# A change to a kernel

A Trainium2 kernel in raw Bass. Each change is traced through the code before it is run; then its result is given, and at the end why.

## The inputs

The reference program's inputs, by name, type and shape:

~~~text
x: float32 [8, 100, 512]
ctx_1024: float32 [8, 722, 512]
L0_attn_Wi: float32 [512, 512]
L0_attn_bi: float32 [512]
L0_attn_Wg: float32 [512, 512]
L0_attn_bg: float32 [512]
L0_attn_Wo: float32 [512, 512]
L0_attn_bo: float32 [512]
L0_xattn_gamma_media: float32 [512]
L0_xattn_beta_media: float32 [512]
L0_xattn_gamma_lat: float32 [512]
L0_xattn_beta_lat: float32 [512]
L0_xattn_Wq: float32 [512, 1024]
L0_xattn_bq: float32 [1024]
L0_xattn_Wkv: float32 [512, 2048]
L0_xattn_bkv: float32 [2048]
L0_xattn_Wo: float32 [1024, 512]
L0_xattn_bo: float32 [512]
L0_ffn_Wr: float32 [512, 8]
L0_ffn_br: float32 [8]
L0_ffn_W1: float32 [8, 512, 2048]
L0_ffn_W2: float32 [8, 2048, 512]
~~~

## The kernel

This version passes the check below. Parts that the changes do not touch are left out, as marked.

~~~python
from contextlib import ExitStack
import numpy as np
import concourse.bass as bass
from concourse import mybir
from concourse.alu_op_type import AluOpType as ALU
F32 = mybir.dt.float32
F32R = mybir.dt.float32r
I32 = mybir.dt.int32
ACT = mybir.ActivationFunctionType
AX = mybir.AxisListType.X
B, T, D = 8, 100, 512
MEDIA = 722
HEADS, DH = 8, 128
INNER = HEADS * DH
FFN, E = 2048, 8
P = 128
ND = D // P
NTOK = B * T
EPS = 1e-5
HALF = 4
HT = HALF * T
MC = -(-MEDIA // P)
KC = MC + 1
# ... lines 24 to 29 stand in the diff
RLAST = ROWS - (RT - 1) * P
GROUPS = [[0, 1], [2, 3], [4, 5, 6]]
GW = 2 * P + RLAST
TILE = 128
# ... lines 34 to 40 stand in the diff
def rows_of(tile):
    return RLAST if tile == RT - 1 else P
def segments(group):
    lo = group[0] * P
    hi = min(ROWS, (group[-1] + 1) * P)
    out = []
    while lo < hi:
        end = min(hi, (lo // T + 1) * T)
# ... lines 49 to 51 left out
class Chain:
    def __init__(self, eng, sem):
        self.eng, self.sem, self.n, self.turn, self.per = eng, sem, 0, None, 0
    def add(self, ins):
        ins.then_inc(self.sem, 1)
        self.n += 1
        return ins
    def join(self):
        v = self.n if self.turn is None else self.turn * self.per + self.n
        self.eng.wait_ge(self.sem, v)
# ... lines 62 to 66 left out
    def again(self):
        assert self.n - self.start == self.per, (self.n - self.start, self.per)
        self.n, self.turn = self.start, None
class Ring:
    def __init__(self, banks, read, begin):
        self.banks, self.read, self.begin, self.n, self.turn, self.per = banks, read, begin, 0, 0, 0
    def at(self, turn, per, first):
        assert per % 2 == 0
# ... lines 75 to 86 left out
class Memory:
    def __init__(self, nc):
        self.nc = nc
        self.at = -(-nc.sbuf_base // 64) * 64
        self.end = nc.sbuf_usable_end
        self.placed = []
    def __call__(self, name, shape, dtype=F32):
        size = int(np.prod(shape[1:])) * 4
        t = self.nc.alloc_sbuf_tensor_at(name, shape, dtype, offset=self.at)
        self.placed.append((t, self.at))
        self.at += -(-size // 64) * 64
        assert self.at <= self.end, (name, self.at, self.end)
        return t
    def over(self, other, name, shape, dtype=F32):
        at = [at for t, at in self.placed if t is other][0]
        return self.nc.alloc_sbuf_tensor_at(name, shape, dtype, offset=at)
def build(nc, a, out):
    mem = Memory(nc)
    ctx = ExitStack()
    def sem(name):
        return ctx.enter_context(nc.semaphore(name))
    bank = [ctx.enter_context(nc.psum_tensor(f"bank{k}", [P, 512], F32)) for k in range(8)]
    def dram(name, shape, dtype=F32):
        return nc.dram_tensor(name, shape, dtype, kind="Internal").ap()
    d_ln = dram("scr_latents", (B, T, D))
    d_x1 = dram("scr_x1", (B, T, D))
    d_q = dram("scr_q", (B, P, ROWS))
    d_c = dram("scr_c", (B, ROWS))
# ... lines 115 to 122 left out
    raw_at = mem.at
    raw = mem("raw", [P, KC, D])
    mvr = mem("mvr", [P, MC, 2])
    rsr = mem("rsr", [P, MC])
    brb = mem("brb", [P, E])
    rec = mem("rec", [P, B + 1, NREC])
    str_ = mem("str_", [P, MC, 6])
# ... lines 130 to 136 left out
    before = mem("before", [P, P])
    ones = mem("ones", [P, P])
    base = mem.at
    wk = mem("wk", [P, HEADS, D])
    wv = mem("wv", [P, ND, INNER])
    wo = mem("wo", [P, HEADS, D])
    base_b = mem.at
    xn_h = mem("xn_h", [P, KC, D], F32R)
# ... lines 145 to 152 stand in the diff
    zt = mem("zt", [P, ND, GW])
    qb = mem("qb", [P, ROWS])
    ot = mem("ot", [P, ROWS])
    x1b = mem("x1b", [P, D])
    x2b = mem("x2b", [P, D])
    x3b = mem("x3b", [P, D])
    x3t = mem("x3t", [P, ND, T])
    cqn = mem("cqn", [P, RT])
    cq = mem("cq", [P, RT])
    stx = mem("stx", [P, 6])
    rbuf = mem("rbuf", [P, NREC])
# ... lines 164 to 169 stand in the diff
    w3_h = [mem(f"w3_h{k}", [P, ND, D], F32R) for k in range(3)]
    w3_l = [mem.over(w3[k], f"w3_l{k}", [P, ND, D], F32R) for k in range(3)]
    crow = mem.over(w3_h[1], "crow", [P, HEADS, HALF, T])
    mem.at = base_b
    xin = mem("xin", [P, B, D])
    xh = mem("xh", [P, B, D])
    hs = mem("hs", [P, ND, NTOK])
# ... lines 177 to 183 left out
    mem.at -= HEADS * HALF * T * 4
# ... lines 185 to 198 left out
    mem.at = base
# ... lines 200 to 209 left out
    after = mem.at
    mem.at = raw_at
# ... lines 212 to 216 left out
    mem.at = after
# ... lines 218 to 242 left out
    s_x = [sem(f"s_xin{b}") for b in range(B)]
    s_w3 = [sem(f"s_w3_{k}") for k in range(3)]
    s_id, s_wk = sem("s_id"), sem("s_wk")
    s_wil = sem("s_wil")
    s_ca, s_wq, s_wb, s_cc, s_zout = sem("s_ca"), sem("s_wq"), sem("s_wb"), sem("s_cc"), sem("s_zout")
    s_dve, s_act, s_pool = sem("s_dve"), sem("s_act"), sem("s_pool")
    s_mva, s_rsa, s_xha, s_tpa, s_tea = sem("s_mva"), sem("s_rsa"), sem("s_xha"), sem("s_tpa"), sem("s_tea")
    s_wa, s_wah, s_wal, s_tha, s_hsh, s_hsl = (sem(n) for n in ("s_wa", "s_wah", "s_wal", "s_tha", "s_hsh", "s_hsl"))
    s_lnout, s_bqs, s_padq, s_padp = sem("s_lnout"), sem("s_bqs"), sem("s_padq"), sem("s_padp")
    s_ugp, s_ugs, s_hsc, s_xr = sem("s_ugp"), sem("s_ugs"), sem("s_hsc"), sem("s_xr")
    s_op, s_x1, s_lnr, s_x1r = sem("s_op"), sem("s_x1"), sem("s_lnr"), sem("s_x1r")
    s_tpl, s_tel, s_qp, s_qe, s_out_a = sem("s_tpl"), sem("s_tel"), sem("s_qp"), sem("s_qe"), sem("s_out_a")
    s_qout = [sem("s_qout0"), sem("s_qout1")]
    s_apart = sem("s_apart")
    s_rawz, s_lat = sem("s_rawz"), sem("s_lat")
    s_cp, s_ce, s_cout = sem("s_cp"), sem("s_ce"), sem("s_cout")
    s_raw, s_rawfree, s_mvr, s_rsr, s_apr, s_ln = (sem(n) for n in (
        "s_raw", "s_rawfree", "s_mvr", "s_rsr", "s_apr", "s_ln"))
    s_qb, s_qbfree, s_x1l, s_x1free, s_x2, s_x2out, s_cq, s_cqfree = (sem(n) for n in (
        "s_qb", "s_qbfree", "s_x1l", "s_x1free", "s_x2", "s_x2out", "s_cq", "s_cqfree"))
    s_tb, s_zb = sem("s_tb"), sem("s_zb")
# ... lines 264 to 269 stand in the diff
    s_w = [sem(f"s_w{k}") for k in range(4)]
    s_wh, s_wl, s_wl2, s_vused = sem("s_wh"), sem("s_wl"), sem("s_wl2"), sem("s_vused")
    s_gat, s_gfree, s_x3g, s_xtp, s_xth, s_xtl = (sem(n) for n in (
        "s_gat", "s_gfree", "s_x3g", "s_xtp", "s_xth", "s_xtl"))
    s_hp, s_gelu, s_htp, s_hth, s_htl, s_yp, s_yo, s_out, s_yofree = (sem(n) for n in (
        "s_hp", "s_gelu", "s_htp", "s_hth", "s_htl", "s_yp", "s_yo", "s_out", "s_yofree"))
    def bc(vec, n, parts=P):
# ... lines 277 to 291 left out
    TB0, HI0 = KC + 2, KC + 2 * ND + 2
    TB_USES = KC + 2 * RT + 1
    ZB_USES = 3 * (ND + 1) + 1
    HI_USES = KC + 2 * ND + 2 * RT
    qbank = [bank[2], bank[3], bank[0], bank[1]]
    s_pair = [(bank[0], bank[1]), (bank[2], bank[3])]
# ... lines 298 to 305 left out
            if chain:
                chain.leave(B - 1)
        body(B - 1, [e for e in plan if e[0][-1] != "+"])
    def steps(run, b, events):
        for what, k in events:
            if what[-1] == "+":
                run(b + 1, [(what[:-1], k)])
# ... lines 313 to 319 stand in the diff
    norms += [("A", 2), ("A", 3), ("B", 2), ("B", 3), ("C", 2), ("C", 3)]
    norms += [("H", b) for b in range(HALF, B)]
    obank = [bank[6], bank[7], bank[0], bank[1], bank[2], bank[3], bank[6], bank[7]]
    stds = [e for e in norms if e[0] in "AB"]
    slot_plan = [("M", 0), ("W", 0), ("M", 1), ("H", 0), ("W", 1), ("M", 2), ("H", 1), ("W", 2), ("O", 0), ("W", 3),
                 ("G", 1), ("M", 3), ("H", 2), ("W", 4), ("O", 1), ("X", 1), ("H", 3), ("W", 5), ("O", 2), ("W", 6),
                 ("O", 3), ("R", 0), ("K", 1), ("W", 7)]
# ... lines 327 to 330 left out
    def slots(eng, body, chain=None, per=0):
# ... lines 332 to 338 left out
        def expert(e):
            at = (lambda r: ctl[0:1, r, e:e + 1]) if isinstance(e, int) else (lambda r: ctl[0:1, r, bass.ds(e, 1)])
            n0 = eng.value_load(at(0), min_val=0, max_val=NSLOT - 2)
            n1 = eng.value_load(at(1), min_val=0, max_val=NSLOT - 2)
# ... lines 343 to 356 left out
    def split_products(pe, dest, pairs, start, stop):
        n = len(pairs)
        for k, ((lh, ll), (rh, rl)) in enumerate(pairs):
            pe.matmul(dest, lh, rh, start=start and k == 0, stop=False)
            pe.matmul(dest, lh, rl, start=False, stop=False)
            last = pe.matmul(dest, ll, rh, start=False, stop=stop and k == n - 1)
        return last
    with ctx:
        block = ctx.enter_context(nc.Block())
        @block.sync
        def _(sp):
            def load_queries(b):
                sp.dma_start(qb[:], d_q[b]).then_inc(s_qb, 16)
            def load_bias_rows(b):
                m = (RT - 1) * P
                sp.dma_start(cqn[:, 0:RT - 1], d_c[b, 0:m].rearrange("(i p) -> p i", p=P),
                             allow_slow_non_contiguous=True).then_inc(s_cq, 16)
                sp.dma_start(cqn[0:RLAST, RT - 1:RT], d_c[b, m:ROWS].rearrange("(p o) -> p o", o=1)).then_inc(s_cq, 16)
# ... lines 375 to 377 left out
                       (ab[:], a["ab"]), (bq[:], a["bq"]), (gl[:], bc(a["gl"], D)), (bl[:], bc(a["bl"], D)),
                       (box[:], bc(a["bo_x"], D)), (gm[:], bc(a["gm"], D)), (bm[:], bc(a["bm"], D)), (bk[:], a["bk"])]
            assert len(loads_a) - 2 == N_CA
            for dst, src in loads_a[:2]:
                sp.dma_start(dst, src).then_inc(s_id, 16)
            for k, name in enumerate(("WiT", "WgT", "WoT")):
                sp.dma_start(w3[k][:], a[name].rearrange("(c p) n -> p c n", p=P)).then_inc(s_w3[k], 16)
# ... lines 385 to 390 stand in the diff
                sp.dma_start(raw[0:MLAST, MC - 1, :], a["ctx"][b, (MC - 1) * P:MEDIA, :]).then_inc(s_raw, 16)
            sp.wait_ge(s_rawz, 1)
            load_context(0, 0)
            sp.dma_start(wq[:], a["Wq"].rearrange("(c p) n -> p c n", p=P)).then_inc(s_wq, 16)
            loads_c = [(desc[:], a["desc"]), (eid[:], a["eid"]), (tokv[0:T, :], a["tokv"]),
                       (before[:], a["before"]), (ones[:], a["ones"]), (ones8[:], a["ones"][:, 0:E]),
                       (inner[:], a["inner"]), (sizes[:], a["sizes"]),
                       (iota[:], a["iota"]), (brb[:], bc(a["br"], E)), (bv[:], a["bv"]),
                       (wr[:], a["Wr"].rearrange("(c p) e -> p c e", p=P))]
            for dst, src in loads_c:
                sp.dma_start(dst, src).then_inc(s_cc, 16)
            assert len(loads_c) == N_CC
            sp.wait_ge(s_op, B)
            sp.dma_start(wk[:], a["WkT"].rearrange("(h p) d -> p h d", p=P)).then_inc(s_wk, 16)
            for b in range(B):
# ... lines 406 to 412 stand in the diff
                    load_queries(0)
                for bb in range(HALF):
                    sp.dma_start(d_q[half * HALF + bb].rearrange("p (h t) -> p h t", h=HEADS), qa[:, :, bb, :]
                                 ).then_inc(s_qout[half], 16)
                sp.wait_ge(s_ce, HEADS * (half + 1))
                for bb in range(HALF):
                    b = half * HALF + bb
                    sp.dma_start(d_c[b:b + 1, :].rearrange("o (h t) -> o h t", h=HEADS), crow[0:1, :, bb, :]
                                 ).then_inc(s_cout, 16)
                if not half:
                    for b in range(B):
                        sp.wait_ge(s_x1r, b + 1)
                        sp.dma_start(d_x1[b], xin[0:T, b, :]).then_inc(s_out_a, 16)
# ... lines 426 to 430 left out
            sp.wait_ge(s_out_a, 16 * B)
            sp.dma_start(d_tok[NTOK:NTOK + 1, :], x2b[0:1, :]).then_inc(s_zout, 16)
            sp.dma_start(x1b[0:T, :], d_x1[0]).then_inc(s_x1l, 16)
            sp.wait_ge(s_zout, 16)
            sp.sem_inc(s_x2out, 16)
            def batch(b, events):
                more = ("T+", 0) in events
# ... lines 438 to 444 stand in the diff
                    load_bias_rows(b + 1)
                else:
                    sp.wait_ge(s_qbfree, B)
                    load_weights(0, 0, range(2))
                    sp.wait_ge(s_vused, 1)
                    load_weights(0, 0, range(2, 4))
                sp.wait_ge(s_x2, b + 1)
# ... lines 452 to 468 left out
        def _(pool):
            ch = Chain(pool, s_pool)
            pool.memset(raw[:], 0.0).then_inc(s_rawz, 1)
            def inv_std(dst, var, n, parts, made, at, done):
                pool.wait_ge(made, at)
# ... lines 474 to 481 left out
            def rows_std(turn):
                inv_std(rsr[:], mvr[:, :, 1], MC, P, s_mvr, turn + 1, s_rsr)
            def norm_rows(turn):
                for c in range(MC):
                    r = MLAST if c == MC - 1 else P
                    pool.wait_ge(s_apr, turn * MC + c + 1)
                    ch.add(pool.tensor_tensor(raw[0:r, c, :], raw[0:r, c, :], gm[0:r, :], ALU.mult))
                    ch.join()
                    ch.add(pool.tensor_tensor(raw[0:r, c, :], raw[0:r, c, :], bm[0:r, :], ALU.add))
# ... lines 491 to 494 left out
            def low_weight(k):
                pool.wait_ge(s_wah, k + 1)
                pool.tensor_tensor(weights_a(k, w3_l, wq_l), weights_a(k, w3, wq), weights_a(k, w3_h, wq_h).bitcast(F32),
                                   ALU.subtract).then_inc(s_wil, 1)
# ... lines 499 to 508 left out
            for n, (what, g) in enumerate(stds):
                k, bs = 1 + "AB".index(what), slice(2 * g, 2 * g + 2)
# ... lines 511 to 517 left out
                ch.add(pool.tensor_scalar(rsx[0:T, 1:2], rsx[0:T, 0:1], EPS, 0.0, ALU.add, ALU.add))
                ch.join()
                ch.add(pool.tensor_tensor(rbuf[0:T, 1:2], rsx[0:T, 1:2], phalf[0:T, 0:1], ALU.pow))
                ch.join()
                pool.sem_inc(s_rsx, 1)
            def run(b, events):
                for what, k in events:
                    if what == "R" and k == 0:
# ... lines 526 to 533 stand in the diff
                    elif what == "L" and k == 0:
                        rows_std(b)
                        norm_rows(b)
            run(0, first)
            batches(pool, lambda b, events: steps(run, b, events), ch, POOL_B)
            router_std(B)
            for q in range(2, 4):
                pool.wait_ge(s_wh, q + 1)
                pool.tensor_tensor(wsl[q][:], stage[q][:], wsh[q][:].bitcast(F32), ALU.subtract).then_inc(s_wl2, 1)
# ... lines 543 to 569 left out
        def _(pe):
# ... lines 571 to 578 left out
            for e in range(ND):
                for w in range(2):
                    pe.wait_ge((s_wil, s_wal)[w], 1)
                    for half in range(2):
# ... lines 583 to 586 left out
                        cols = slice(half * HT, (half + 1) * HT)
                        split_products(
                            pe, bank[n % 4][:, 0:HT],
                            [((w3_h[w][:, c, e * P:(e + 1) * P], w3_l[w][:, c, e * P:(e + 1) * P]),
                              (xa_h[:, c, cols], xa_l[:, c, cols])) for c in range(ND)], True, True).then_inc(s_ugp, 1)
                        n += 1
            pe.wait_ge(s_wil, 2)
            for b, chunks in ([(0, [0, 1, 2]), (1, [0, 1, 2]), (0, [3]), (1, [3])]
# ... lines 595 to 600 left out
                cols = slice(b * T, (b + 1) * T)
                last = split_products(pe, obank[b][0:T, :],
                                      [((hs_h[:, c, cols], hs_l[:, c, cols]), (w3_h[2][:, c, :], w3_l[2][:, c, :]))
# ... lines 604 to 607 left out
            def latents(half):
                for bb in range(HALF):
                    b = half * HALF + bb
# ... lines 611 to 618 left out
            for half in range(2):
                pe.wait_ge(s_tel, HALF * (half + 1))
                for h in range(HEADS):
                    n = half * HEADS + h
# ... lines 623 to 626 left out
                    cols = slice(half * HT, (half + 1) * HT)
                    split_products(
                        pe, bank[n % 4][:, 0:HT],
                        [((wq_h[:, c, h * P:(h + 1) * P], wq_l[:, c, h * P:(h + 1) * P]),
                          (xa_h[:, c, cols], xa_l[:, c, cols])) for c in range(ND)], True, True).then_inc(s_qp, 1)
                if not half:
                    latents(1)
                for h in range(HEADS):
                    n = half * HEADS + h
# ... lines 636 to 644 left out
            tb, zb = rings()
            for s in s_zread:
                pe.sem_inc(s, 1)
            def apart():
                pe.sem_inc(s_apart, 1)
            def run(b, events):
                for what, k in events:
# ... lines 652 to 658 stand in the diff
                        if r < P:
                            apart()
                        for c in range(ND):
                            last = pe.transpose(t[:, c * P:c * P + r], raw[0:r, k, c * P:(c + 1) * P], ident[0:r, 0:r])
                        last.then_inc(s_tb, 1)
                    elif what == "Q":
                        dc, hg = k // 2, k % 2
                        if k == 0:
                            pe.wait_ge(s_qb, b * 16 + 16)
                        if k >= 4:
                            pe.wait_ge(s_qread, b * 2 * ND + k - 3)
                        elif not isinstance(b, int) or b > 0:
                            pe.wait_ge(s_exp, b * RT - (k < 2))
                        for hh in range(4):
                            h = hg * 4 + hh
                            last = pe.matmul(qbank[k % 4][:, hh * T:(hh + 1) * T], wk[:, h, dc * P:(dc + 1) * P],
                                             qb[:, h * T:(h + 1) * T], start=True, stop=True)
                        last.then_inc(s_qp2, 1)
                    elif what == "S":
                        if k == 0:
                            tb.all_read(pe)
                            pe.wait_ge(s_qread, (b + 1) * 2 * ND)
                        elif k >= 2:
# ... lines 682 to 692 stand in the diff
                        pe.wait_ge(s_p, b * RT + k + 1)
                        r = rows_of(k)
                        for chunks in (range(0, 4), range(4, KC)):
                            tb.free(pe)
                            t, _, _ = tb.take()
                            if r < P:
                                apart()
                            for n, c in enumerate(chunks):
                                last = pe.transpose(t[:, n * P:n * P + r], pr[k % 3][0:r, c * P:(c + 1) * P],
                                                    ident[0:r, 0:r])
                            last.then_inc(s_tb, 1)
                    elif what == "Z":
                        g, dc = k
                        if k == (0, 0):
                            pe.wait_ge(s_xnl, b * KC + KC)
                        if dc == 0:
                            tb.all_read(pe)
# ... lines 710 to 720 stand in the diff
                        z, _, _ = zb.take()
                        for h, c0, c1 in segments(GROUPS[k]):
                            for dc in range(ND):
                                last = pe.matmul(z[:, c0 - lo:c1 - lo], wv[:, dc, h * P:(h + 1) * P],
                                                 zt[:, dc, c0 - lo:c1 - lo], start=dc == 0, stop=dc == ND - 1)
                        last.then_inc(s_zb, 1)
                    elif what == "Y":
# ... lines 728 to 732 left out
                        last.then_inc(s_zb, 1)
# ... lines 734 to 748 left out
            def batch(b, events):
                tb.at(b, TB_USES, TB0)
                zb.at(b, ZB_USES, 0)
# ... lines 752 to 772 left out
            def slot(n, e, last):
                for what, k in slot_plan:
                    if what == "X":
                        tokens(n + 1)
                    elif what == "M":
# ... lines 778 to 783 left out
                        split_products(
# ... lines 785 to 793 left out
                    elif what == "O":
# ... lines 795 to 799 left out
                        last = split_products(
# ... lines 801 to 807 left out
        def _(act):
            def high_weight(k):
                act.wait_ge((s_w3 + [s_wq, s_wq])[k], 16)
                act.copy(weights_a(k, w3_h, wq_h), weights_a(k, w3, wq)).then_inc(s_wah, 1)
            high_weight(0)
            high_weight(1)
            for b in range(B):
                act.wait_ge(s_tpa, b + 1)
                act.copy(xa_h[:, :, b * T:(b + 1) * T], bank[b][:, 0:ND * T].rearrange("p (c t) -> p c t", c=ND)
# ... lines 817 to 820 left out
            for e in range(ND):
                if e >= 2:
                    act.wait_ge(s_hsc, e - 1)
                for w, dst in enumerate((ug, gg)):
                    for half in range(2):
                        act.wait_ge(s_ugp, n + 1)
                        act.activation(dst[e % 2][:, half * HT:(half + 1) * HT], bank[n % 4][:, 0:HT],
                                       (ACT.Identity, ACT.Sigmoid)[w], bias=ab[:, w, e:e + 1]).then_inc(s_ugs, 1)
# ... lines 829 to 832 left out
                act.copy(hs_h[:, e, :], hs[:, e, :]).then_inc(s_hsh, 1)
# ... lines 834 to 837 left out
            def latents(half):
                for b in range(half * HALF, (half + 1) * HALF):
                    act.wait_ge(s_tpl, b + 1)
                    act.copy(xa_h[:, :, b * T:(b + 1) * T], tbank[b % 2][:, 0:ND * T].rearrange("p (c t) -> p c t", c=ND)
                             ).then_inc(s_tha, 1)
            latents(0)
            for half in range(2):
                for h in range(HEADS):
                    n = half * HEADS + h
                    act.wait_ge(s_qp, n + 1)
                    if half and not h:
                        act.wait_ge(s_qout[0], 16 * HALF)
                        act.wait_ge(s_cout, 16 * HALF)
                    act.activation(qa[:, h, :, :].rearrange("p b t -> p (b t)"), bank[n % 4][:, 0:HT], ACT.Identity,
                                   bias=bqs[:, h:h + 1], scale=float(DH) ** -0.5).then_inc(s_qe, 1)
                if not half:
                    latents(1)
                for h in range(HEADS):
                    n = half * HEADS + h
                    act.wait_ge(s_cp, n + 1)
                    act.copy(crow[0:1, h, :, :].rearrange("p b t -> p (b t)"), zbank[n % 2][0:1, 0:HT]
                             ).then_inc(s_ce, 1)
            act.wait_ge(s_out_a, 16 * B)
            act.wait_ge(s_lnout, 16 * B)
            tb, zb = rings()
            def run(b, events):
                for what, k in events:
                    if what == "T":
                        t, _, n = tb.take()
                        act.wait_ge(s_tb, n)
                        c0, w = tcols(k)
# ... lines 869 to 875 stand in the diff
                        act.copy(qt_h[:, dc, hg * 4 * T:(hg + 1) * 4 * T], qbank[k % 4][:, 0:4 * T]).then_inc(s_hi, 1)
# ... lines 877 to 891 stand in the diff
                        col = (k - g[0]) * P
                        for chunks in (range(0, 4), range(4, KC)):
                            t, _, u = tb.take()
                            act.wait_ge(s_tb, u)
                            n = len(chunks)
                            act.copy(pt_h[:, chunks[0]:chunks[0] + n, col:col + r],
                                     t[:, 0:n * P].rearrange("p (c q) -> p c q", c=n)[:, :, 0:r]).then_inc(s_hi, 1)
                    elif what == "Z":
                        g, dc = k
                        w = sum(rows_of(i) for i in GROUPS[g])
                        z, read, n = zb.take()
                        act.wait_ge(s_zb, n)
                        act.copy(zt[:, dc, 0:w], z[:, 0:w]).then_inc(read, 1)
                    elif what in ("V", "Y"):
                        zb.take()
                    elif what == "R" and k == 2:
                        t, _, n = tb.take()
                        act.wait_ge(s_tb, n)
                        act.copy(x3t[:], t[:, 0:ND * T].rearrange("p (c t) -> p c t", c=ND)).then_inc(s_x3t, 1)
            def batch(b, events):
                tb.at(b, TB_USES, TB0)
                zb.at(b, ZB_USES, 0)
# ... lines 914 to 916 left out
            def high_weights(e, q):
                act.wait_ge(s_w[q % 4], e * 32 + 16 * (q // 4) + 16)
                act.copy(wsh[q][:], stage[q % 4][:]).then_inc(s_wh, 1)
            def tokens(n):
                act.wait_ge(s_xtp, n + 1)
                act.copy(xg_h[:], bank[4][:].rearrange("p (c t) -> p c t", c=ND)).then_inc(s_xth, 1)
            def slot(n, e, last):
                for what, k in slot_plan:
# ... lines 925 to 934 left out
                    elif what == "H":
                        act.wait_ge(s_htp, n * NF + k + 1)
                        act.copy(ht_h[k % 2][:], bank[2 + k % 2][:].rearrange("p (c t) -> p c t", c=4)
# ... lines 938 to 948 left out
        def _(dve):
# ... lines 950 to 957 left out
            def rows_stats(turn):
                dve.wait_ge(s_raw, turn * 32 + 32)
                for c in range(MC):
                    r = MLAST if c == MC - 1 else P
                    ch.add(dve.bn_stats(str_[0:r, c, :], raw[0:r, c, :]))
                ch.join()
                dve.sem_inc(s_apart, 1)
                for c in range(MC):
                    r = MLAST if c == MC - 1 else P
                    ch.add(dve.bn_aggr(mvr[0:r, c, :], str_[0:r, c, :]))
                tally(s_mvr)
            def rows_norm(turn):
                dve.wait_ge(s_rsr, turn + 1)
                for c in range(MC):
                    r = MLAST if c == MC - 1 else P
                    dve.tensor_scalar(raw[0:r, c, :], raw[0:r, c, :], mvr[0:r, c, 0:1], rsr[0:r, c:c + 1],
                                      ALU.subtract, ALU.mult).then_inc(s_apr, 1)
            def low(dst, src, high):
                return dve.tensor_tensor(dst, src, high.bitcast(F32), ALU.subtract)
            def low_weight(k):
                dve.wait_ge(s_wah, k + 1)
                low(w3_l[k][:], w3[k][:], w3_h[k][:]).then_inc(s_wal, 1)
            def low_rows(b, n, src, done):
                dve.wait_ge(s_tha, n + 1)
                part = (slice(None), slice(None), slice(b * T, (b + 1) * T))
                low(xa_l[part], src[:, 0:ND * T].rearrange("p (c t) -> p c t", c=ND), xa_h[part]
# ... lines 984 to 994 left out
            for b in range(B):
                dve.tensor_scalar(xh[0:T, b, :], xin[0:T, b, :], mva[0:T, 0, b, 0:1], rsa[0:T, 0, b:b + 1],
                                  ALU.subtract, ALU.mult).then_inc(s_xha, 1)
# ... lines 998 to 1001 left out
            ch.add(dve.tensor_scalar(bqs[:], bq[:], float(DH) ** -0.5, None, ALU.mult))
            tally(s_bqs)
            for e in range(ND):
                g, u = gg[e % 2], ug[e % 2]
                dve.wait_ge(s_ugs, 4 * e + 4)
                ch.add(dve.tensor_scalar(og[:], g[:], -1.0, 1.0, ALU.mult, ALU.add))
                ch.join()
                ch.add(dve.tensor_tensor(u[:], u[:], og[:], ALU.mult))
                ch.add(dve.memset(g[:].rearrange("p (b t) -> p b t", b=B)[:, :, 0:1], 0.0))
                ch.join()
                dve.tensor_tensor_scan(hs[:, e, :], g[:], u[:], 0.0, ALU.mult, ALU.add).then_inc(s_hsc, 1)
                dve.wait_ge(s_hsh, e + 1)
                low(hs_l[:, e, :], hs[:, e, :], hs_h[:, e, :]).then_inc(s_hsl, 1)
                if e < 2:
                    (rows_stats, rows_norm)[e](0)
            for what, g in norms:
# ... lines 1018 to 1030 left out
                elif what == "B":
                    dve.wait_ge(s_rsa, stds.index(("A", g)) + 2)
                    for b in bs:
                        ch.add(dve.tensor_scalar(xh[0:T, b, :], xin[0:T, b, :], mva[0:T, 1, b, 0:1],
                                                 rsa[0:T, 1, b:b + 1], ALU.subtract, ALU.mult))
# ... lines 1036 to 1042 left out
                elif what == "C":
                    dve.wait_ge(s_rsa, stds.index(("B", g)) + 2)
                    for b in bs:
                        ch.add(dve.scalar_tensor_tensor(xh[0:T, b, :], xh[0:T, b, :], mva[0:T, 2, b, 0:1], gl[0:T, :],
                                                        ALU.subtract, ALU.mult))
                    ch.join()
                    for b in bs:
                        dve.scalar_tensor_tensor(xh[0:T, b, :], xh[0:T, b, :], rsa[0:T, 2, b:b + 1], bl[0:T, :],
                                                 ALU.mult, ALU.add).then_inc(s_lnr, 1)
                elif what == "H":
                    low_rows(g, B + g, tbank[g % 2], s_tel)
# ... lines 1054 to 1061 stand in the diff
            def high_part():
                hi[0] += 1
                dve.wait_ge(s_hi, hi[1] * HI_USES + hi[0])
            def low_weights(e, q):
                dve.wait_ge(s_wh, e * NW + q + 1)
                low(wsl[q][:], stage[q % 4][:], wsh[q][:]).then_inc(s_wl, 1)
            def run(b, events):
                for what, k in events:
                    if what == "T":
                        t, read, _ = tb.take()
                        high_part()
                        c0, w = tcols(k)
                        low(xt_l[:, :, c0:c0 + w], t[:].rearrange("p (c n) -> p c n", c=ND)[:, :, 0:w],
                            xt_h[:, :, c0:c0 + w]).then_inc(read, 1)
                    elif what == "Q":
# ... lines 1077 to 1107 stand in the diff
                        g = [g for g in GROUPS if k in g][0]
                        col = (k - g[0]) * P
                        for chunks in (range(0, 4), range(4, KC)):
                            t, read, _ = tb.take()
                            high_part()
                            n = len(chunks)
                            part = (slice(None), slice(chunks[0], chunks[0] + n), slice(col, col + r))
                            low(pt_l[part], t[:, 0:n * P].rearrange("p (c q) -> p c q", c=n)[:, :, 0:r],
                                pt_h[part]).then_inc(read, 1)
                    elif what == "Z":
                        zb.take()
                    elif what == "V":
                        lo = GROUPS[k][0] * P
                        z, read, n = zb.take()
                        dve.wait_ge(s_zb, n)
# ... lines 1123 to 1128 left out
                    elif what == "Y":
# ... lines 1130 to 1133 left out
                        dve.wait_ge(s_zb, n)
# ... lines 1135 to 1151 left out
                    elif what == "R" and k == 1:
                        dve.wait_ge(s_rsx, b + 1)
                        ch.add(dve.tensor_scalar(x3b[0:T, :], x2b[0:T, :], rbuf[0:T, 0:1], rbuf[0:T, 1:2],
                                                 ALU.subtract, ALU.mult))
# ... lines 1156 to 1166 left out
            def batch(b, events):
                tb.at(b, TB_USES, TB0)
                zb.at(b, ZB_USES, 0)
                hi[0], hi[1] = HI0, b
                steps(run, b, events)
            split_at = first.index(("S", 0))
            run(0, first[:split_at])
# ... lines 1174 to 1179 stand in the diff
            run(B, [("R", k) for k in range(4)])
            ch.join()
            dve.wait_ge(s_x2out, 16 * (B + 1))
            t = slice(0, T)
            be = "p b e -> p (b e)"
            lg = rec[t, 1:B + 1, 2:NREC]
            ch.add(dve.reduce_max(lmx[t, :], lg, AX))
# ... lines 1187 to 1189 left out
            ch.add(dve.tensor_tensor(eq[t].rearrange(be), eq[t].rearrange(be), desc[t].rearrange(be), ALU.mult))
            ch.join()
            ch.add(dve.reduce_max(kmx[t, :], eq[t], AX))
# ... lines 1193 to 1196 left out
            ch.add(dve.tensor_tensor_scan(upto[:].rearrange("p e b -> p (e b)"), inner[:].rearrange("p e b -> p (e b)"),
                                          bank[1][:, 0:B * E], 0.0, ALU.mult, ALU.add))
# ... lines 1199 to 1204 left out
            ch.add(dve.tensor_tensor(tmp[t], tmp[t], oh[t], ALU.mult))
            ch.add(dve.reduce_sum(ovc[:], cmp_[:].rearrange("p j e -> p e j"), AX))
            ch.join()
            ch.add(dve.reduce_sum(rank[t, :], tmp[t], AX))
# ... lines 1209 to 1212 left out
            ch.add(dve.reduce_sum(jt[t, :], cmr[t].rearrange("p j b -> p b j"), AX))
            ch.add(dve.tensor_tensor_scan(ove[:], ones8[:], ovc[:], 0.0, ALU.mult, ALU.add))
            ch.join()
            ch.add(dve.tensor_tensor(ovb[:], ove[:], ovc[:], ALU.subtract))
            ch.add(dve.tensor_tensor(slot_of[:, 1, :], ove[:], eid[:, 0, :], ALU.add))
            ch.add(dve.scalar_tensor_tensor(pin[t, :], jt[t, :], -float(TILE), rank[t, :], ALU.mult, ALU.add))
# ... lines 1219 to 1223 left out
            ch.add(dve.tensor_tensor(tmp[t], oh[t], slot_of[t, 0:1, :].broadcast_to([T, B, E]), ALU.mult))
            ch.join()
            ch.add(dve.reduce_sum(pb[t, :], tmp[t], AX))
# ... lines 1227 to 1235 left out
            ch.add(dve.tensor_tensor(ohv[t], ohs[t].unsqueeze(2).broadcast_to([T, B, 4, NSLOT]),
                                     vals[t].unsqueeze(3).broadcast_to([T, B, 4, NSLOT]), ALU.mult))
# ... lines 1238 to 1250 left out
            def norm_tokens(n):
# ... lines 1252 to 1254 left out
                ch.add(dve.tensor_scalar(x3g[:], gat[:], cur[:, 1:2], cur[:, 2:3], ALU.subtract, ALU.mult))
# ... lines 1256 to 1260 left out
            def split_tokens(n):
                dve.wait_ge(s_xth, n + 1)
                low(xg_l[:], bank[4][:].rearrange("p (c t) -> p c t", c=ND), xg_h[:]).then_inc(s_xtl, 1)
            def slot(n, e, last):
                for what, k in slot_plan:
# ... lines 1266 to 1276 left out
                    elif what == "H":
                        dve.wait_ge(s_hth, n * NF + k + 1)
                        low(ht_l[k % 2][:], bank[2 + k % 2][:].rearrange("p (c t) -> p c t", c=4), ht_h[k % 2][:]
                            ).then_inc(s_htl, 1)
                    elif what == "R":
                        dve.wait_ge(s_yp, n * NF + NF)
                        dve.wait_ge(s_yofree, n + 1)
                        dve.scalar_tensor_tensor(yo[:], bank[6][:], pg[:], x2g[:], ALU.mult, ALU.add
# ... lines 1285 to 1292 left out
def kernel(**inputs):
# ... lines 1294 to 1297 left out
    arrays = {
# ... lines 1299 to 1311 left out
        "desc": np.broadcast_to(np.arange(E, 0, -1, dtype=np.float32), (P, B, E)).copy(),
        "eid": np.broadcast_to(np.arange(E, dtype=np.float32), (P, B, E)).copy(),
        "tokv": np.arange(-NTOK, 0, dtype=np.float32).reshape(B, T).T.copy(),
        "before": np.triu(np.ones((P, P), np.float32), 1) - np.float32(1),
        "inner": np.broadcast_to((np.arange(B) > 0).astype(np.float32), (P, E, B)).copy(),
        "sizes": np.broadcast_to(TILE * np.arange(1, NOV + 1, dtype=np.float32), (P, NOV)).copy(),
        "ones": np.ones((P, P), np.float32),
        "iota": np.broadcast_to(np.arange(P, dtype=np.float32), (P, P)).copy(),
# ... lines 1320 to 1329 left out
~~~

## The check

Each version is built for the chip and then run in the instruction-level simulator with its race detector on. The run must end, and the outputs must be finite and agree with the reference within bounds. A version can fail by a data race, a semaphore race, a deadlock, NaN or inf, wrong values, a read of memory that it has not written, or a refusal by the build. The simulator fills memory that was never written with NaN and refuses most reads of bytes that still belong to an earlier tile. The race detector takes semaphore waits and drains, with what follows from them, as order. Queue order serves between TensorE's matmuls and transposes, except in the row-tile case below; on another engine it does not order a compute instruction's write after an earlier compute instruction's read, whatever the distance. It also counts as data races, when nothing orders them, two engines on one PSUM bank and 32-partition quadrant, reads included; two matmuls from different row tiles of one tiling mode into one bank and quadrant; and two Pool instructions in which different Q7 cores both read or both write the same 16 partitions, the cores being counted from each operand's start partition. A wait on an engine's compute instruction covers its earlier compute instructions. Most reads of SBUF or PSUM bytes last written under another tensor's name are refused, padding included.

## Change 1, to the kernel above

~~~diff
--- before.py
+++ after.py
@@ -24,6 +24,10 @@
 MLAST = MEDIA - (MC - 1) * P
 KEYS = MEDIA + T
 KPAD = KC * P
+LAT0 = P - MLAST
+KLAST = KEYS - (KC - 1) * P
+DUP = P // 2
+assert 0 < LAT0 < T and KLAST <= DUP
 SH = [412, KEYS - 412]
 ROWS = HEADS * T
 RT = -(-ROWS // P)
@@ -34,7 +38,7 @@
 NOV = NTOK // TILE
 NSLOT = E + NOV + 1
 N_CA, N_WB, N_CC = 9, 2, 12
-POOL_B, DVE_B = 4 + 2 * MC, 56
+POOL_B, DVE_B = 4 + 2 * MC, 58
 FC = 512
 NF = FFN // FC
 NREC = 2 + E
@@ -145,8 +149,8 @@
     xn_l = mem("xn_l", [P, KC, D], F32R)
     xt_h = mem("xt_h", [P, ND, KEYS + 2], F32R)
     xt_l = mem("xt_l", [P, ND, KEYS + 2], F32R)
-    qt_h = mem("qt_h", [P, ND, RT * P], F32R)
-    qt_l = mem("qt_l", [P, ND, RT * P], F32R)
+    qt_h = mem("qt_h", [P, ND, ROWS + RLAST], F32R)
+    qt_l = mem("qt_l", [P, ND, ROWS - RLAST], F32R)
     pr = [mem(f"pr{k}", [P, KPAD]) for k in range(3)]
     pt_h = mem("pt_h", [P, KC, GW], F32R)
     pt_l = mem("pt_l", [P, KC, GW], F32R)
@@ -164,6 +168,7 @@
     mvx = mem("mvx", [P, 2])
     rsx = mem("rsx", [P, 2])
     smx = mem("smx", [P, 6])
+    sl = [mem(f"sl{k}", [P, SH[k]]) for k in range(2)]
     rsm = mem("rsm", [P, 8])
     mem.at = base
     w3 = [mem(f"w3_{k}", [P, ND, D]) for k in range(3)]
@@ -264,6 +269,7 @@
     s_tread, s_zread = [sem("s_tread0"), sem("s_tread1")], [sem("s_zread0"), sem("s_zread1")]
     s_hi, s_xnh, s_xnl, s_s, s_nb, s_exp, s_p, s_qp2, s_qread = (sem(n) for n in (
         "s_hi", "s_xnh", "s_xnl", "s_s", "s_nb", "s_exp", "s_p", "s_qp2", "s_qread"))
+    s_slc = sem("s_slc")
     s_mvx, s_rsx, s_x3, s_x3t, s_lp = (sem(n) for n in ("s_mvx", "s_rsx", "s_x3", "s_x3t", "s_lp"))
     s_lm, s_gate, s_oh, s_rk, s_ohv, s_tp, s_idx, s_ctl = (sem(n) for n in (
         "s_lm", "s_gate", "s_oh", "s_rk", "s_ohv", "s_tp", "s_idx", "s_ctl"))
@@ -313,7 +319,7 @@
             else:
                 run(b, [(what, k)])
     def tcols(c):
-        return (c * P, min(P, MEDIA - c * P)) if c < MC else (MEDIA, T)
+        return c * P, min(P, KEYS - c * P)
     def weights_a(k, three, q):
         return three[k][:] if k < 3 else q[:, (k - 3) * ND // 2:(k - 2) * ND // 2, :]
     norms = [("A", 0), ("A", 1), ("B", 0), ("B", 1), ("C", 0), ("C", 1)] + [("H", b) for b in range(HALF)]
@@ -385,6 +391,10 @@
                 if k == 1:
                     for dst, src in loads_a[2:]:
                         sp.dma_start(dst, src).then_inc(s_ca, 16)
+            def load_latents(b):
+                sp.dma_start(raw[MLAST:P, MC - 1, :], d_ln[b, 0:LAT0, :]).then_inc(s_lat, 16)
+                for at in (0, DUP):
+                    sp.dma_start(raw[at:at + KLAST, MC, :], d_ln[b, LAT0:T, :]).then_inc(s_lat, 16)
             def load_context(b, turn):
                 sp.dma_start(raw[:, 0:MC - 1, :], a["ctx"][b, 0:(MC - 1) * P, :].rearrange("(c p) d -> p c d", p=P)
                              ).then_inc(s_raw, 16)
@@ -406,7 +416,7 @@
                 sp.wait_ge(s_lnr, b + 1)
                 sp.dma_start(d_ln[b], xh[0:T, b, :]).then_inc(s_lnout, 16)
             sp.wait_ge(s_lnout, 16 * B)
-            sp.dma_start(raw[0:T, MC, :], d_ln[0]).then_inc(s_lat, 16)
+            load_latents(0)
             for half in range(2):
                 sp.wait_ge(s_qe, HEADS * (half + 1))
                 if half:
@@ -438,7 +448,7 @@
                 if more:
                     sp.wait_ge(s_rawfree, b + 1)
                     load_context(b + 1, b + 1)
-                    sp.dma_start(raw[0:T, MC, :], d_ln[b + 1]).then_inc(s_lat, 16)
+                    load_latents(b + 1)
                     sp.wait_ge(s_qbfree, b + 1)
                     load_queries(b + 1)
                     sp.wait_ge(s_cqfree, b + 1)
@@ -526,8 +536,14 @@
                         router_std(b)
                     elif what == "X":
                         pool.wait_ge(s_xnh, b * KC + k + 1)
-                        pool.tensor_tensor(xn_l[:, k, :], raw[:, k, :], xn_h[:, k, :].bitcast(F32), ALU.subtract
-                                           ).then_inc(s_xnl, 1)
+                        if k < KC - 1:
+                            pool.tensor_tensor(xn_l[:, k, :], raw[:, k, :], xn_h[:, k, :].bitcast(F32), ALU.subtract
+                                               ).then_inc(s_xnl, 1)
+                        else:
+                            part = (slice(DUP, P), k, slice(None))
+                            pool.wait_ge(s_xnl, b * KC + k)
+                            pool.tensor_tensor(xn_l[part], raw[part], xn_l[part].bitcast(F32), ALU.subtract
+                                               ).then_inc(s_xnl, 1)
                         if k == KC - 1:
                             pool.wait_ge(s_xnl, b * KC + KC)
                             pool.sem_inc(s_rawfree, 1)
@@ -652,7 +668,7 @@
                     if what == "T":
                         if k == 0:
                             pe.wait_ge(s_ln, b + 1)
-                            pe.wait_ge(s_lat, b * 16 + 16)
+                            pe.wait_ge(s_lat, b * 48 + 48)
                         tb.free(pe)
                         t, _, _ = tb.take()
                         r = tcols(k)[1]
@@ -682,11 +698,19 @@
                             pe.wait_ge(s_exp, b * RT + k - 1)
                         at = 0
                         for half in range(2):
-                            last = split_products(
-                                pe, s_pair[k % 2][half][:, 0:SH[half]],
-                                [((qt_h[:, c, k * P:(k + 1) * P], qt_l[:, c, k * P:(k + 1) * P]),
-                                  (xt_h[:, c, at:at + SH[half]], xt_l[:, c, at:at + SH[half]])) for c in range(ND)],
-                                True, True)
+                            cols = slice(at, at + SH[half])
+                            if k < RT - 1:
+                                last = split_products(
+                                    pe, s_pair[k % 2][half][:, 0:SH[half]],
+                                    [((qt_h[:, c, k * P:(k + 1) * P], qt_l[:, c, k * P:(k + 1) * P]),
+                                      (xt_h[:, c, cols], xt_l[:, c, cols])) for c in range(ND)], True, True)
+                            else:
+                                for c in range(ND):
+                                    both = qt_h[:, c, k * P:k * P + 2 * RLAST]
+                                    pe.matmul(s_pair[k % 2][half][0:2 * RLAST, 0:SH[half]], both, xt_h[:, c, cols],
+                                              start=c == 0, stop=False)
+                                    last = pe.matmul(s_pair[k % 2][half][0:2 * RLAST, 0:SH[half]], both, xt_l[:, c, cols],
+                                                     start=False, stop=c == ND - 1)
                             at += SH[half]
                         last.then_inc(s_s, 1)
                     elif what == "PT":
@@ -710,11 +734,13 @@
                         w = sum(rows_of(i) for i in GROUPS[g])
                         zb.free(pe)
                         z, _, _ = zb.take()
+                        d = slice(dc * P, (dc + 1) * P)
                         split_products(
-                            pe, z[:, 0:w],
-                            [((xn_h[:, c, dc * P:(dc + 1) * P], xn_l[:, c, dc * P:(dc + 1) * P]),
-                              (pt_h[:, c, 0:w], pt_l[:, c, 0:w])) for c in range(KC)],
-                            True, True).then_inc(s_zb, 1)
+                            pe, z[:, 0:w], [((xn_h[:, c, d], xn_l[:, c, d]), (pt_h[:, c, 0:w], pt_l[:, c, 0:w]))
+                                            for c in range(KC - 1)], True, False)
+                        pe.matmul(z[:, 0:w], xn_l[:, KC - 1, d], pt_h[:, KC - 1, 0:w], start=False, stop=False)
+                        pe.matmul(z[:, 0:w], xn_h[:, KC - 1, d], pt_l[:, KC - 1, 0:w], start=False, stop=True
+                                  ).then_inc(s_zb, 1)
                     elif what == "V":
                         lo = GROUPS[k][0] * P
                         zb.all_read(pe)
@@ -869,7 +895,11 @@
                         act.copy(xt_h[:, :, c0:c0 + w], t[:].rearrange("p (c n) -> p c n", c=ND)[:, :, 0:w]
                                  ).then_inc(s_hi, 1)
                     elif what == "X":
-                        act.copy(xn_h[:, k, :], raw[:, k, :]).then_inc(s_xnh, 1)
+                        if k < KC - 1:
+                            act.copy(xn_h[:, k, :], raw[:, k, :]).then_inc(s_xnh, 1)
+                        else:
+                            act.copy(xn_h[0:DUP, k, :], raw[0:DUP, k, :])
+                            act.copy(xn_l[:, k, :], raw[:, k, :]).then_inc(s_xnh, 1)
                     elif what == "Q":
                         dc, hg = k // 2, k % 2
                         act.wait_ge(s_qp2, b * 2 * ND + k + 1)
@@ -877,15 +907,23 @@
                     elif what == "S":
                         if k == 0:
                             act.wait_ge(s_padp, 1)
+                        if k == RT - 1:
+                            act.wait_ge(s_s, b * RT + k + 1)
+                            for half in range(2):
+                                act.copy(sl[half][0:RLAST, 0:SH[half]], s_pair[k % 2][half][RLAST:2 * RLAST, 0:SH[half]]
+                                         ).then_inc(s_slc, 1)
                         act.wait_ge(s_nb, b * RT + k + 1)
+                        m = rows_of(k)
                         p, (s0, s1) = pr[k % 3], s_pair[k % 2]
-                        nb = smx[:, 4 + k % 2:5 + k % 2]
-                        cut = MEDIA - SH[0]
-                        r = rsm[:, 4 * (k % 2):4 * (k % 2) + 3]
-                        act.activation(p[:, 0:SH[0]], s0[:, 0:SH[0]], ACT.Exp, bias=nb, accum_out=r[:, 0:1])
-                        act.activation(p[:, SH[0]:MEDIA], s1[:, 0:cut], ACT.Exp, bias=nb, accum_out=r[:, 1:2])
-                        act.activation(p[:, MC * P:MC * P + T], s1[:, cut:SH[1]], ACT.Exp, bias=nb,
-                                       accum_out=r[:, 2:3]).then_inc(s_exp, 1)
+                        if k == RT - 1:
+                            s0, s1 = sl
+                        nb = smx[0:m, 4 + k % 2:5 + k % 2]
+                        o, tail = 4 * (k % 2), SH[1] - KLAST
+                        act.activation(p[0:m, 0:SH[0]], s0[0:m, 0:SH[0]], ACT.Exp, bias=nb, accum_out=rsm[0:m, o:o + 1])
+                        act.activation(p[0:m, SH[0]:KEYS], s1[0:m, 0:SH[1]], ACT.Exp, bias=nb,
+                                       accum_out=rsm[0:m, o + 1:o + 2])
+                        act.activation(p[0:m, MC * P + DUP:MC * P + DUP + KLAST], s1[0:m, tail:SH[1]], ACT.Exp, bias=nb
+                                       ).then_inc(s_exp, 1)
                     elif what == "PT":
                         r = rows_of(k)
                         g = [g for g in GROUPS if k in g][0]
@@ -1054,8 +1092,6 @@
             dve.wait_ge(s_qe, 2 * HEADS)
             ch.add(dve.memset(x2b[:], 0.0))
             ch.add(dve.memset(cqn[:], 0.0))
-            ch.add(dve.memset(qt_h[:, :, ROWS:RT * P].bitcast(F32), 0.0))
-            ch.add(dve.memset(qt_l[:, :, ROWS:RT * P].bitcast(F32), 0.0))
             tally(s_padq)
             tb, zb = rings()
             hi = [0, 0]
@@ -1077,31 +1113,46 @@
                         dc, hg = k // 2, k % 2
                         high_part()
                         cols = slice(hg * 4 * T, (hg + 1) * 4 * T)
-                        low(qt_l[:, dc, cols], qbank[k % 4][:, 0:4 * T], qt_h[:, dc, cols]).then_inc(s_qread, 1)
+                        if hg:
+                            n = 4 * T - RLAST
+                            low(qt_h[:, dc, ROWS:ROWS + RLAST], qbank[k % 4][:, n:4 * T], qt_h[:, dc, ROWS - RLAST:ROWS])
+                            cols = slice(4 * T, ROWS - RLAST)
+                        else:
+                            n = 4 * T
+                        low(qt_l[:, dc, cols], qbank[k % 4][:, 0:n], qt_h[:, dc, cols]).then_inc(s_qread, 1)
                         if k == 2 * ND - 1:
                             dve.sem_inc(s_qbfree, 1)
                             dve.wait_ge(s_cq, b * 32 + 32)
                             ch.add(dve.tensor_copy(cq[:], cqn[:]))
                             tally(s_cqfree)
                     elif what == "S":
-                        dve.wait_ge(s_s, b * RT + k + 1)
                         s0, s1 = s_pair[k % 2]
-                        ch.add(dve.reduce_max(smx[:, 0:1], s0[:, 0:SH[0]], AX))
-                        ch.add(dve.reduce_max(smx[:, 1:2], s1[:, 0:SH[1]], AX))
+                        m = rows_of(k)
+                        if k < RT - 1:
+                            dve.wait_ge(s_s, b * RT + k + 1)
+                        else:
+                            for half in range(2):
+                                dve.wait_ge(s_slc, b * 2 + half + 1)
+                                part = (slice(0, RLAST), slice(0, SH[half]))
+                                ch.add(dve.tensor_tensor(sl[half][part], s_pair[k % 2][half][part], sl[half][part], ALU.add))
+                            ch.join()
+                            s0, s1 = sl
+                        ch.add(dve.reduce_max(smx[0:m, 0:1], s0[0:m, 0:SH[0]], AX))
+                        ch.add(dve.reduce_max(smx[0:m, 1:2], s1[0:m, 0:SH[1]], AX))
                         ch.join()
-                        c = cq[:, k:k + 1]
-                        ch.add(dve.scalar_tensor_tensor(smx[:, 2:3], smx[:, 0:1], smx[:, 1:2], c, ALU.max, ALU.add))
+                        c = cq[0:m, k:k + 1]
+                        ch.add(dve.scalar_tensor_tensor(smx[0:m, 2:3], smx[0:m, 0:1], smx[0:m, 1:2], c, ALU.max, ALU.add))
                         ch.join()
-                        dve.tensor_tensor(smx[:, 4 + k % 2:5 + k % 2], c, smx[:, 2:3], ALU.subtract
+                        dve.tensor_tensor(smx[0:m, 4 + k % 2:5 + k % 2], c, smx[0:m, 2:3], ALU.subtract
                                           ).then_inc(s_nb, 1)
                     elif what == "N":
                         dve.wait_ge(s_exp, b * RT + k + 1)
-                        o = 4 * (k % 2)
-                        ch.add(dve.reduce_sum(rsm[:, o + 3:o + 4], rsm[:, o:o + 3], AX))
+                        o, m = 4 * (k % 2), rows_of(k)
+                        ch.add(dve.reduce_sum(rsm[0:m, o + 3:o + 4], rsm[0:m, o:o + 2], AX))
                         ch.join()
-                        ch.add(dve.reciprocal(rsm[:, o + 3:o + 4], rsm[:, o + 3:o + 4]))
+                        ch.add(dve.reciprocal(rsm[0:m, o + 3:o + 4], rsm[0:m, o + 3:o + 4]))
                         ch.join()
-                        dve.tensor_scalar(pr[k % 3][:], pr[k % 3][:], rsm[:, o + 3:o + 4], None, ALU.mult
+                        dve.tensor_scalar(pr[k % 3][0:m, :], pr[k % 3][0:m, :], rsm[0:m, o + 3:o + 4], None, ALU.mult
                                           ).then_inc(s_p, 1)
                     elif what == "PT":
                         r = rows_of(k)
@@ -1174,6 +1225,9 @@
             dve.wait_ge(s_qout[1], 16 * HALF)
             for k in range(3):
                 ch.add(dve.memset(pr[k][:], 0.0))
+            dve.wait_ge(s_out_a, 16 * B)
+            dve.wait_ge(s_lnout, 16 * B)
+            ch.add(dve.memset(xn_h[DUP:P, KC - 1, :].bitcast(F32), 0.0))
             tally(s_padp)
             run(0, first[split_at:])
             batches(dve, batch, ch, DVE_B)
~~~

### Trace

1. Hunks in order.
- Constants: LAT0 = 128 − 82 = 46, KLAST = 822 − 768 = 54, DUP = 64; DVE_B 56 → 58.
- `qt_h` becomes [128, 4, 832], `qt_l` [128, 4, 768]; `sl0`/`sl1` are new ([128, 412], [128, 410]); `s_slc` is new.
- `tcols`: chunk 5 is (640, 128), chunk 6 is (768, 54).
- SP: `load_latents`, three DMAs on `s_lat`, at two call sites.
- Pool X, chunk 6: works on partitions 64–127 only, with an extra `s_xnl` wait.
- PE T waits `s_lat` 48 per batch; PE S tile 6 has a 64-column stationary; PE Z has two products for chunk 6.
- ACT X chunk 6, ACT S (copies to `sl`, new `pr` layout).
- DVE: `qt` memsets removed, Q, S and N altered, `xn_h` memset added.

2. Space. `qt` shrinks by 4·4·(896·2 − 1600) = 3072 bytes. `sl` adds 1664 + 1664 = 3328. Net growth is 256 bytes; the total cannot be formed because allocation lines are left out. Buffers from `pr` to `smx` move down by 3072. Does one now meet the live `qa`? SP calls `load_queries(0)` before the second half's `qout`, so `qb` must avoid `qa`. From `base_b`, `qt` now ends at 80640, `pr` at 91392, `pt` at 107520, `zt` at 112128, where `qb` starts. The lines placing `qa` are left out, so nothing is found here. `pr` still waits `s_qout[1]`.

3. Latent loads. `raw[82:128, 5]` gets latents 0–45; `raw[0:54, 6]` and `raw[64:118, 6]` both get 46–99. Rows 54–63 and 118–127 keep the Pool `memset(raw[:], 0.0)`, under the name `raw`. Context DMA and norms of chunk 5 stop at partition 82, so they are disjoint. Three increments of 16 give 48, and the wait is `b * 48 + 48`: 48, 192 for b = 3, 384 for b = 7. Only the full count is waited for, as the Trainium skill's DMA page demands. The next load waits `s_rawfree`, which follows all of X.

4. T. Chunk 6 transposes `raw[0:54, 6]` into xt columns 768–821; chunk 5 fills 640–767. Keys are then contiguous, 822 in all. `r < P` now calls `apart` once instead of twice; no printed wait is on `s_apart`, which both PE and DVE raise. Ring uses stay one per chunk, so TB_USES holds.

5. Q. For hg = 1, n = 400 − 32 = 368. The first `low` reads bank columns 368–399 and `qt_h` 768–799 and writes `qt_h` 800–831; the second writes `qt_l` 400–767, also 368 wide. Only the second raises `s_qread`, and a wait on it covers the first. Can the new write overtake S 6 of the previous batch? DVE waits `s_hi`, ACT waited `s_qp2`, and PE issued that Q after S 6, because ACT already overwrote columns 768–799 of the same dc in that Q. It closes. The removed memsets fed columns 800–895, which nothing reads now except 800–831, written in Q. `s_padq` is still raised by `tally`.

6. S tile 6 on PE. `both = qt_h[:, c, 768:832]`: 32 high columns, then 32 low. Against xt_h and xt_l it gives rows 0–31 = qh·(xh+xl), rows 32–63 = ql·(xh+xl). Start is set at c = 0 only; the PSUM page says that clears the bank for the quadrants written, here 0 and 1, and both matmuls of every c write the same ones. Widths 412 and 410 fit a bank.

7. ACT copies `s_pair[0][half][32:64]` to `sl[half][0:32]` after `s_s`, raising `s_slc` each time. DVE waits `b * 2 + half + 1`: 1, 2; for b = 7, 15, 16. It then adds bank rows 0–31 to `sl`, one PSUM input only, starts aligned at 0. Do the engines collide in PSUM? ACT half 1 is bank 1, quadrant 1, while DVE half 0 is bank 0, quadrant 0. No. `ch.join()` separates the adds from `reduce_max`.

8. Reuse of `sl`. ACT exps read `sl`, and ACT writes it next batch; queue order alone would not serve. ACT waits `s_s` of the new tile 6, and PE waited `s_exp` `b * RT + k - 1`, beyond the old tile 6. DVE's reads end before `s_nb`, which ACT waited for. DVE's write is before `s_nb`, ACT's exp after. Banks 0 and 1 are rewritten by Q k = 2, 3 after `s_exp`, and that follows both the copies and the adds.

9. Does the ACT↔DVE handshake deadlock? ACT S 6 waits PE, copies, then waits `s_nb`; DVE S 6 waits the copies, then gives `s_nb`. Engines walk one event order through `steps`, so ACT events before S 6 need nothing of DVE after S 6 in the printed branches. DVE no longer waits `s_s` itself at k = 6, but ACT did before `s_slc`; the exps of tiles 4 and 5 precede the copies on ACT, so the rewrite of `smx` is covered as well.

10. Exps. Columns 0–411 and 412–821 with accumulators; 832–885 repeats keys 768–821 (tail = 356) without one. N sums `o:o + 2`, so nothing is counted twice. Columns 822–831 and 886–895 stay zero from the memset of `pr`. For tile 6 only rows 0–31 are used, and PT reads `[0:32]`.

11. X chunk 6. ACT writes `xn_h[0:64]` high and `xn_l[0:128]` high; Pool turns `xn_l[64:128]` into raw − high. Pool starts at partition 64, so different Q7 cores serve those partitions than in X 5. The GPSIMD page says consecutive Pool instructions are no barrier. The line `pool.wait_ge(s_xnl, b * KC + k)` waits for X 5 (6, 27 for b = 3, 55 for b = 7), covering earlier ones; afterwards `wait_ge(s_xnl, b * KC + KC)` stands. `router_std` joins after its printed operations. It closes.

12. Z chunk 6. `xn_l`·`pt_h` = xh·ph (rows 0–53) + xl·ph (64–117); `xn_h`·`pt_l` = xh·pl, with `xn_h[64:128]` zero. These are the three products. The zero rows come from the DVE memset after `s_out_a` and `s_lnout` (those bytes lay under `xin`), ahead of `s_padp`; PE reaches Z only after later DVE work (`s_p`). ACT never writes rows 64–127 of `xn_h` chunk 6. ACT's new write of `xn_l` meets old Z reads: the plan is left out, but ACT writes `xn_h` chunk 6 at that very point and `xn_h` is read by the same Z matmuls, so whatever orders one orders the other. In batch 0 ACT has waited `s_lnout` for `xh`.

13. Can the new waits before `s_padp` hang? ACT already waits for both `s_out_a` and `s_lnout` before its first T, on which DVE's earlier `first` events depend through `s_hi`. No cycle is added.

14. Chain count. Tile 6 adds two `ch.add`; all other counts per batch stand: 58. The new memset lies outside `batches`.

15. Legality. New engine starts are partitions 0, 32 and 64, with 32 or 64 partitions; Pool touches SBUF only; F32R targets of memset go through `bitcast(F32)`.

16. Weighing. No fault is found. The riskiest new access is the partition-64 Pool subtraction in place on `xn_l`, closed by `pool.wait_ge(s_xnl, b * KC + k)`; next is the `sl` reuse, closed by the `s_exp` wait in PE S. What stays open is the unseen placement of phase A buffers against the 3072-byte shift. The forecast is a pass.

Verdict before the run: it passes the check (chance of passing: 79 in 100).

### Result

The version passed the check. It also gave the right result on a Trainium2 chip.

## Why change 1 passed

A near version failed with a data race:

~~~text
RaceCondition: Single-core race (core 0)
WRITE(xn_h_74) without proper synchronization with prior op READ(xin_112) that updates s_out_a to 112, but this WRITE only waited on s_out_a >= 0. The prior op is SDMA packets on HWDGE queue of SP (qSPDynamicHW) engines 0,1,2,3,4,5,6,7,8,9 (#63 on engine 0).
Prior Instruction I-282 :  SP DMACopy wait:S[s_x1r]>=7 out=[dt.float32@scr_x1_set+307200:[[512, 100], [1, 512]]] in=[dt.float32@xin_112_set+3072:[[4096, 100], [1, 512]]] queue=qSPDynamicHW mode=Copy oob_is_err=True cce_op=AluOpType.bypass single_packet=False ant_dge_precooked=True  update:S[s_out_a]+=16
[cut]
~~~

From that version to this one:

~~~diff
--- before.py
+++ after.py
@@ -542,4 +542,5 @@
                         else:
                             part = (slice(DUP, P), k, slice(None))
+                            pool.wait_ge(s_xnl, b * KC + k)
                             pool.tensor_tensor(xn_l[part], raw[part], xn_l[part].bitcast(F32), ALU.subtract
                                                ).then_inc(s_xnl, 1)
@@ -1092,5 +1093,4 @@
             ch.add(dve.memset(x2b[:], 0.0))
             ch.add(dve.memset(cqn[:], 0.0))
-            ch.add(dve.memset(xn_h[DUP:P, KC - 1, :].bitcast(F32), 0.0))
             tally(s_padq)
             tb, zb = rings()
@@ -1226,4 +1226,7 @@
             for k in range(3):
                 ch.add(dve.memset(pr[k][:], 0.0))
+            dve.wait_ge(s_out_a, 16 * B)
+            dve.wait_ge(s_lnout, 16 * B)
+            ch.add(dve.memset(xn_h[DUP:P, KC - 1, :].bitcast(F32), 0.0))
             tally(s_padp)
             run(0, first[split_at:])
~~~

The easiest place to break is the zeroing of `xn_h[DUP:P, KC - 1, :]`. `xn_h` and `xin` are both placed from `base_b`. Chunk 6 of `xn_h` covers bytes 12288 to 14335 of that region in each partition, exactly the row of `xin[:, 6, :]`. SP still reads `xin[0:T, 6, :]` in `sp.dma_start(d_x1[b], xin[0:T, b, :])`, so partitions 64 to 99 are shared.

The message names this pair. It gives a `WRITE(xn_h_74)` against I-282, which reads at `xin_112_set+3072` (6 × 512 elements) and takes `s_out_a` to 112 (7 × 16). In the near version the memset stood before `tally(s_padq)`, and the write "only waited on s_out_a >= 0".

This version puts it after `dve.wait_ge(s_out_a, 16 * B)`, which needs 128, so all eight stores have finished reading. The deciding rule is the message's: a write over bytes that a DMA reads must be ordered after that read, for example by a wait on that DMA's semaphore. The Trainium skill's DMA page supports it, since only the full count shows that a transfer is done.

The memset still precedes the first Z read, because PE waits `s_p`, raised by later DVE work. The passing kernel before the change had no such memset; ACT, which wrote that chunk, waited `s_out_a` first.

The trace in hindsight. The forecast was right. Step 12 decided it: it saw that the zeroed bytes "lay under `xin`" and closed them with the waits on `s_out_a` and `s_lnout`. Step 13 rightly found no cycle from those waits.

Step 15 is false in "with 32 or 64 partitions": the new `act.copy(xn_l[:, k, :], raw[:, k, :])` covers 128, as step 11 itself says.

Step 16 ranked the Pool subtraction riskiest; the message concerns the memset instead. The near version also lacked `pool.wait_ge(s_xnl, b * KC + k)`, but that line has no part in the reported pair, so this run does not test it separately.

Step 2 left open where `qa` lies against the moved buffers, step 9 rested on an event order only partly printed, and step 12's reuse of `xn_l` on a plan left out. The pass shows no fault from these in the simulator, and the chip's result was right.

To carry over. When a one-time memset is added to a buffer laid over an earlier phase's buffer, compute which bytes it shares and check that the write is ordered after every earlier access to them, each DMA's read included.
